# A change to a kernel

A Trainium2 kernel in raw Bass. Each change is traced through the code before it is run; then its result is given, and at the end why.

## The inputs

From the reference program:

~~~python
kernel_name = 'mk_adj_ffn_d1_adj_r2_54eb05'
~~~

The reference program's inputs, by name, type and shape:

~~~text
x: float32 [1354, 256]
adj: float32 [1354, 1354]
L0_gnn_Wq: float32 [256, 2048]
L0_gnn_Wk: float32 [256, 2048]
L0_gnn_Wv: float32 [256, 2048]
L0_gnn_Wout: float32 [2048, 256]
L0_ffn_Wg: float32 [256, 8]
L0_ffn_bg: float32 [8]
L0_ffn_W1: float32 [8, 256, 1024]
L0_ffn_b1: float32 [8, 1024]
L0_ffn_W2: float32 [8, 1024, 256]
L0_ffn_b2: float32 [8, 256]
~~~

## The kernel

This version passes the check below. Parts that the changes do not touch are left out, as marked.

~~~python
from contextlib import ExitStack
import concourse.bass as bass
from concourse import mybir
ALU = mybir.AluOpType
ACT = mybir.ActivationFunctionType
AX = mybir.AxisListType
F32 = mybir.dt.float32
F16 = mybir.dt.float16
I32 = mybir.dt.int32
U32 = mybir.dt.uint32
P = 128
N = 1354
D = 256
H = 8
E = 8
FF = 1024
DT = D // P
FT = FF // P
T = (N + P - 1) // P
TAIL = N - (T - 1) * P
TP = T // 2
NP = T * P
BLOCKS = (2 * N + E * (P - 1)) // P
CLASSES = (0, 2, 1, 3, 4, 5, 6, 7)
# ... lines 25 to 32 stand in the diff
EPS = 1e-5
S_X = 2.0 ** 8
S_W = 2.0 ** 9
S_Q = 2.0 ** 5
S_V = 2.0 ** 8
# ... lines 38 to 41 left out
S_ACC = S_V
# ... lines 43 to 47 left out
class Map:
    def __init__(self, arena):
        self.arena, self.at = arena, 0
    def take(self, cols, dt):
        size = 4 if dt in (F32, I32, U32) else 2
        view = self.arena[:, self.at // 2:(self.at + cols * size) // 2]
        self.at += cols * size
        return view if dt == F16 else view.bitcast(dt)
def build(nc, x, xp, adj, Wq, Wk, Wv, Wout, Wg, bg, W1, b1, W2, b2, out, w_split, yn_rows):
    with ExitStack() as ctx:
        def sb(name, shape, dt):
# ... lines 59 to 65 stand in the diff
        ident16 = sb("ident16", [P, P], F16)
        wscale = sb("wscale", [P, 1], F32)
        zero = sb("zero", [P, 1], F32)
        b1T = sb("b1T", [P, E * FT], F32)
        sums = sb("sums", [P, T], F32)
        rowmax = sb("rowmax", [P, T], F32)
        pool_credit = sb("pool_credit", [P, 1], F32)
        dve_credit = sb("dve_credit", [P, 2], F32)
        shift = sb("shift", [P, 1], F32)
# ... lines 75 to 80 stand in the diff
        rstd = sb("rstd", [P, T], F32)
# ... lines 82 to 94 stand in the diff
        vo = m.take(2 * T * D, F16).rearrange("p (s t d) -> p s t d", s=2, d=D)
        wo_s = m.take(2 * DT * D, F16).rearrange("p (s f n) -> p s f n", s=2, f=DT)
        wo_in = m.take(DT * D, F32).rearrange("p (f n) -> p f n", f=DT)
        at_bias = m.at
# ... lines 99 to 103 left out
        stage = m.take(3 * 1024, F32).rearrange("p (s n) -> p s n", s=3)
        assert m.at <= 2 * ARENA, m.at
        split_out = stage[:, 2, :].bitcast(F16).rearrange("p (s n) -> p s n", s=2)
        b1rows = logits[0:E * FT, 0:P]
        ROOM = 9
# ... lines 109 to 117 stand in the diff
        we_end = f.at
        w1_s = [we[:, :, 2048 * s:2048 * (s + 1)].rearrange("p e (f n) -> p e f n", f=DT) for s in range(2)]
        w2_s = [we[:, :, 4096 + 2048 * s:4096 + 2048 * (s + 1)].rearrange("p e (f n) -> p e f n", f=FT)
                for s in range(2)]
# ... lines 122 to 135 left out
        f.at = max(f.at, at_stage)
# ... lines 137 to 177 left out
        jexp = f.take(BLOCKS + 1, F32)
        jword = f.take(QUADS, F32)
        block_expert = f.take(QUADS, I32)
        assert f.at <= 2 * ARENA, f.at
# ... lines 182 to 187 stand in the diff
        H_BANK, Y_BANK = 1, 3
# ... lines 189 to 195 stand in the diff
            qk_done logits_done shift_ready exp_done p_hi p_lo turned_hi turned_lo av_hi_done av_done recip_ready norm_ready acc_done
            stage_free piece_loaded0 piece_loaded1 piece_hi piece_scaled piece_stored
            stats2_done meanvar2_done var2_done std2_done rstd2_done yn_ready ynsp_hi ynsp_lo ynT_done ynT_ready
            gate_in wg_hi wg_lo gate_done glog_ready top8_ready idx_ready idxf_ready gap_ready expgap_ready den_ready gate1_ready
# ... lines 200 to 211 left out
        assert N % 8 == 2 and CLASS_N[0] + CLASS_N[1] == CLASS_N[2] + CLASS_N[3]
        assert CLASS_N[4:8] == (N // 8,) * 4
        PAIR = (4, 0, 2) * 2 + (4, 0, 6, 2, 4, 6) + (6, 4, 6)
        def pair(k):
# ... lines 216 to 233 stand in the diff
        def sl(buf, t):
            return buf[:, bass.ds(t, 1), :].rearrange("p t n -> p (t n)")
        W1r = W1.rearrange("e k n -> (e k) n")
# ... lines 237 to 242 left out
        def token_rows(dram, view):
            left = N + P - NP
            return ((dram[0:NP, :].rearrange("(t p) d -> p t d", p=P), view), (dram[NP:N + P, :], view[0:left, 0, :]))
# ... lines 246 to 259 stand in the diff
            def expert_piece(n):
                e, q = n // 4, n % 4
                sp.wait_ge(s["stage_free"], n + 1)
                if q < 2:
                    src = W1r[e * D + q * P:e * D + (q + 1) * P, :]
                    dst = stage[:, q % 2, :]
                else:
                    src = W2r[e * FF + (q - 2) * 512:e * FF + (q - 1) * 512, :].rearrange("(f p) n -> p f n", p=P)
                    dst = stage[:, q % 2, :].rearrange("p (f n) -> p f n", n=D)
                sp.dma_start(dst, src).then_inc(s[f"piece_loaded{q % 2}"], 16)
            def turn(h, t):
                i = h * T + t
                sp.wait_ge(s["p_hi"], i + 1)
                if t < 2:
                    sp.wait_ge(s["proj_done"], GROUPS * (h + 1))
                else:
                    sp.wait_ge(s["av_hi_done"], i - 1)
                sp.dma_start_transpose(probT[:, i % 2, 0, :].rearrange("p (c n) -> p c n", n=P), prow[:, 0, :]).then_inc(s["turned_hi"], 16)
                sp.wait_ge(s["p_lo"], i + 1)
                if t >= 2:
# ... lines 280 to 291 stand in the diff
            sp.wait_ge(s["prob_pad"], 1)
            piece = 0
# ... lines 294 to 299 stand in the diff
                wout(h + 1)
                for _ in range(min(4, 4 * E - piece)):
                    expert_piece(piece)
                    piece += 1
            assert piece == 4 * E
            def expert_in(e):
                sp.dma_start(we[:, e, :].rearrange("p (k n) -> p k n", k=4), w_split[e * P:(e + 1) * P, :, :]).then_inc(expert_loaded[e], 16)
            def experts_in(es):
                for e in es:
                    sp.wait_ge(expert_loaded[e], 16)
                    sp.sem_inc(s["experts_ready"], 1)
            h = H - 1
            sp.wait_ge(s["proj_done"], GROUPS * h + 12)
            expert_in(0)
            for t in range(T):
                turn(h, t)
                if t == 2:
                    sp.wait_ge(s["piece_stored"], 16 * 4 * E)
                    sp.dma_start(wg_sb, Wg.rearrange("(f p) e -> p f e", p=P)).then_inc(s["gate_in"], 16)
                    sp.dma_start(bgbc, bg.partition_broadcast(P)).then_inc(s["gate_in"], 16)
            expert_in(1)
            expert_in(2)
            sp.wait_ge(s["qk_done"], T * H)
            expert_in(3)
            sp.wait_ge(s["acc_done"], T * H + 1)
            sp.dma_start(b2bc, b2.partition_broadcast(P)).then_inc(s["b2_loaded"], 16)
# ... lines 326 to 328 left out
            sp.wait_ge(s["mixed"], 16 * BLOCKS)
        @block.gpsimd
        def _(pool):
            gp = nc.gpsimd
            gp.memset(ident[:], 0.0).then_inc(s["consts_ready"], 1)
            pool.wait_ge(s["consts_ready"], 1)
            gp.affine_select(out=ident[:], in_=ident[:], compare_op=ALU.not_equal, fill=1.0, base=0,
                             pattern=[[-1, P]], channel_multiplier=1).then_inc(s["consts_ready"], 1)
            pool.wait_ge(s["consts_ready"], 2)
# ... lines 338 to 372 stand in the diff
            gp.iota(ids_i[:, 0:T], pattern=[[P, T]], base=1, channel_multiplier=1).then_inc(s["route_ints"], 1)
            gp.iota(ids_i[:, T:T + 1], pattern=[[1, 1]], base=N + 1, channel_multiplier=1).then_inc(s["route_ints"], 1)
            gp.memset(chosen, 0.0).then_inc(s["route_ints"], 1)
            gp.memset(rowok, 1.0).then_inc(s["route_ints"], 1)
            gp.memset(tri, 1.0).then_inc(s["route_ints"], 1)
            gp.memset(ones, 1.0).then_inc(s["route_consts"], 1)
            gp.memset(onesr, 1.0).then_inc(s["route_consts"], 1)
            pool.wait_ge(s["route_ints"], 7)
            gp.tensor_scalar(iota_f, iota_i, 1.0, None, ALU.mult).then_inc(s["route_consts"], 1)
            gp.tensor_scalar(jb_f, jb_i, 1.0, None, ALU.mult).then_inc(s["route_consts"], 1)
            gp.tensor_scalar(ids, ids_i, 1.0, None, ALU.mult).then_inc(s["route_consts"], 1)
# ... lines 384 to 388 left out
            gp.tensor_tensor(ids[:, 0:T], ids[:, 0:T], rowok[:, :, 0], ALU.mult).then_inc(s["route_consts"], 1)
            for k in range(2):
                pool.wait_ge(s["block_hot_ready"], k + 1)
                gp.tensor_tensor(block_id[:, k, :, :], block_hot[:, k, :, :],
                                 ids[:, 0:T].unsqueeze(2).to_broadcast([P, T, BLOCKS]), ALU.mult).then_inc(s["block_id_ready"], 1)
# ... lines 394 to 403 left out
            for j in range(BLOCKS):
# ... lines 405 to 413 left out
                gp.indirect_dma_start(out[:, :], bass.IndirectOffsetOnAxis(ap=token[:, j:j + 1], axis=0), yb[:, j % YR, :], None,
                                      compute_op=ALU.add).then_inc(s["mixed"], 16)
        @block.scalar
        def _(act):
            A = nc.scalar
            def copy(dst, src, scale):
                return A.activation(dst, src, ACT.Copy, scale=scale)
            def weights_hi(chunks):
# ... lines 422 to 436 stand in the diff
                if i > 0:
                    act.wait_ge(s["p_lo"], i)
                A.activation(prob[:, 0:N], logits, ACT.Exp, bias=shift[:], scale=1.0 / HALF,
                             accum_out=col(sums, t)).then_inc(s["exp_done"], 1)
            def probs_hi(h, t):
# ... lines 442 to 445 left out
                copy(prow[:, 0, 0:N], prob[:, 0:N], 1.0).then_inc(s["p_hi"], 1)
            def group(h, k):
                act.wait_ge(s["proj_done"], GROUPS * h + k + 1)
                dst, src, scale = group_io(k, 0)
                copy(dst, src, scale).then_inc(s["proj_hi"], 1)
            def bias_scaled(t):
                act.wait_ge(s["masks_made"], t + 1)
                copy(bias[:, t, :], bias[:, t, :], S_LOGIT / HALF).then_inc(s["masks_scaled"], 1)
            def head(h, first=False, last=False):
                if not first:
# ... lines 456 to 473 stand in the diff
                    bias_scaled(2)
                for t in range(1, T if last else T - 1):
                    probs(h, t)
# ... lines 477 to 482 stand in the diff
                if last:
                    act.wait_ge(s["var2_done"], 1)
# ... lines 485 to 491 stand in the diff
            head(H - 1, last=True)
            for t in range(T + 2):
                if t == 5:
                    act.wait_ge(s["var2_done"], 2)
                    A.activation(std[:, T - 1:T], std[:, T - 1:T], ACT.Sqrt).then_inc(s["std2_done"], 1)
                if t < T:
                    act.wait_ge(s["yn_ready"], t + 1)
                    copy(ynsp[:, t, 0, :], yn[:, t, :], S_X).then_inc(s["ynsp_hi"], 1)
                if t >= 2:
                    act.wait_ge(s["ynT_done"], t - 1)
                    copy(ynT[:, t - 2, :, :, :].rearrange("p s f n -> p (s f n)"), ynT_ps[(t - 2) % 4], 1.0).then_inc(s["ynT_ready"], 1)
                if t == T:
                    act.wait_ge(s["ynsp_lo"], T)
                    for rows, view in token_rows(yn_rows, ynsp.rearrange("p t s d -> p t (s d)")):
                        A.dma_start(rows, view).then_inc(s["yn_stored"], 16)
            A.activation(act_dummy[:, 1:2], zero[:], ACT.Exp)
            act.wait_ge(s["gap_ready"], 1)
            A.activation(expgap, gap, ACT.Exp).then_inc(s["expgap_ready"], 1)
            A.activation(act_dummy[:, 2:3], zero[:], ACT.Gelu)
            def gelu(j, e):
                for ft in range(FT):
                    if ft % 4 == 0:
                        act.wait_ge(s["ex_h"], 2 * j + ft // 4 + 1)
                        act.wait_ge(s["ex_h_lo"], 2 * j + ft // 4 + 1)
# ... lines 516 to 520 left out
            for rows, view in token_rows(out, acc[:, :, :]):
                A.dma_start(rows, view).then_inc(s["base_stored"], 16)
            act.wait_ge(s["block_expert_ready"], 1)
            gelu(0, experts_of(A, 0)[0])
            with act.Fori(0, QUADS) as i:
                e = experts_of(A, i)
                for u in range(4):
                    gelu(4 * i + u + 1, e[u + 1])
        @block.vector
# ... lines 530 to 536 stand in the diff
                    V.bn_aggr(meanvar[:, t, :], stats[:, t, :]).then_inc(s["meanvar%s_done" % tag], 1)
                dve.wait_ge(s["meanvar%s_done" % tag], b)
                V.tensor_scalar(std[:, a:b], meanvar[:, a:b, 1], eps, None, ALU.add).then_inc(s["var%s_done" % tag], 1)
            def row_scales(tag, a, b, n):
                dve.wait_ge(s["std%s_done" % tag], n)
                V.reciprocal(rstd[:, a:b], std[:, a:b]).then_inc(s["rstd%s_done" % tag], 1)
# ... lines 543 to 565 stand in the diff
                        dve.wait_ge(s["w_hi"], c + 1)
                        V.scalar_tensor_tensor(w_split_part(c, 1), w_in[c], S_W, w_split_part(c, 0), ALU.mult, ALU.subtract
                                               ).then_inc(s["w_lo"], 1)
            def row_logits(h, t):
# ... lines 570 to 574 left out
                V.tensor_tensor_reduce(logits, flat[:, 512 * S_BANK[t % 2]:512 * S_BANK[t % 2] + N], bias[:, t, :], HALF / S_LOGIT, -3.0e38,
                                       ALU.add, ALU.max, col(rowmax, t)).then_inc(s["logits_done"], 1)
            def row_shift(h, t):
                i = h * T + t
                dve.wait_ge(s["logits_done"], i + 1)
                V.tensor_scalar(shift[:], col(rowmax, t), -1.0 / HALF, LN_P, ALU.mult, ALU.add).then_inc(s["shift_ready"], 1)
# ... lines 581 to 593 left out
                V.scalar_tensor_tensor(acc[:, t, :], ps[:, O_BANK[t % 2], 0:D], norm[:], acc[:, t, :], ALU.mult, ALU.add).then_inc(s["acc_done"], 1)
            def mask_part(t):
                dve.wait_ge(adj_in[[a <= t < b for a, b in ADJ].index(True)], 16)
                if t == 0:
                    dve.wait_ge(s["w_lo"], 11)
                if t >= 2:
                    dve.wait_ge(s["masks_ready"], t - 1)
                V.tensor_scalar(masked[t % 2], bias[:, t, :], 0.0, S_LOGIT * MASKED, ALU.is_equal, ALU.mult).then_inc(s["masks_made"], 1)
            def expert_inputs(t):
                if t < T:
                    normalise(yn, acc, t).then_inc(s["yn_ready"], 1)
                if t >= 1:
                    dve.wait_ge(s["ynsp_hi"], t)
                    V.scalar_tensor_tensor(ynsp[:, t - 1, 1, :], yn[:, t - 1, :], S_X, ynsp[:, t - 1, 0, :],
                                           ALU.mult, ALU.subtract).then_inc(s["ynsp_lo"], 1)
            def group(h, k):
                dve.wait_ge(s["proj_hi"], GROUPS * h + k + 1)
                hi, src, scale = group_io(k, 0)
                lo, _, _ = group_io(k, 1)
                V.scalar_tensor_tensor(lo, src, scale, hi, ALU.mult, ALU.subtract).then_inc(s["proj_lo"], 1)
            def stats2(t):
                dve.wait_ge(s["acc_done"], T * (H - 1) + t + 2)
                row_stats("2", t)
            def head(h, first=False, last=False):
                if not first:
                    probs_lo(h - 1, T - 1)
                group(h, 0)
# ... lines 621 to 653 stand in the diff
                    row_shift(h, t)
                    if t >= 2:
# ... lines 656 to 661 stand in the diff
                            stats2(t - LAG)
                    if last and t == 8:
                        dve.wait_ge(s["wg_hi"], 1)
                        V.scalar_tensor_tensor(wg_s[:, 1, :, :], wg_sb, S_W, wg_s[:, 0, :, :], ALU.mult, ALU.subtract).then_inc(s["wg_lo"], 1)
                if last:
                    gather_rows(h, T - 3)
                    stats2(T - 3)
# ... lines 669 to 676 left out
                    dve.wait_ge(s["acc_done"], T * H + 1)
                    row_stats("2", T - 1)
                    row_vars("2", T - 1, T, EPS * S_ACC * S_ACC)
                    for t in range(5, T - 1):
                        expert_inputs(t)
                    row_scales("2", T - 1, T, 2)
# ... lines 683 to 694 stand in the diff
            head(H - 1, last=True)
            dve.wait_ge(s["gate_done"], 1)
            V.scalar_tensor_tensor(glog, glog_ps, 1.0 / (S_X * S_W), bgbc.unsqueeze(1).to_broadcast([P, T, E]),
                                   ALU.mult, ALU.add).then_inc(s["glog_ready"], 1)
# ... lines 699 to 702 left out
            V.tensor_tensor(gap, top8[:, :, 1], top8[:, :, 0], ALU.subtract).then_inc(s["gap_ready"], 1)
# ... lines 704 to 709 left out
            for k in range(2):
                V.tensor_tensor(one[:, k, :, :], iota_f[:, 0:E].unsqueeze(1).to_broadcast([P, T, E]),
                                idxf[:, :, k:k + 1].to_broadcast([P, T, E]), ALU.is_equal).then_inc(s["onehot_ready"], 1)
            dve.wait_ge(s["onehot_ready"], 2)
            V.tensor_tensor(chosen[:, 0:T, :], one[:, 0, :, :], one[:, 1, :, :], ALU.add).then_inc(s["chosen_ready"], 1)
# ... lines 715 to 760 left out
            for u in range(4, -1, -1):
                dst = block_expert[0:1, :] if u == 0 else jword[0:1, :]
# ... lines 763 to 787 left out
            def h_parts(j):
                for half in range(2):
                    src = hid[:, 512 * half:512 * (half + 1)]
# ... lines 791 to 819 left out
            for a in range(2):
                for k in range(2):
                    V.tensor_tensor(block_gate[:, a, k, :, :], block_hot[:, k, :, :],
                                    gate_s[:, a, k, :].unsqueeze(2).to_broadcast([P, T, BLOCKS]), ALU.mult).then_inc(s["block_gate_ready"], 1)
            V.scalar_tensor_tensor(acc[:, :, :], acc[:, :, :], 1.0 / S_ACC, yn, ALU.mult, ALU.add).then_inc(s["base_ready"], 1)
# ... lines 825 to 828 left out
            V.tensor_scalar(slot_gate, gate_ps, 1.0 / S_G, None, ALU.mult).then_inc(s["slot_gate_ready"], 1)
# ... lines 830 to 836 left out
        def _(pe):
            M = nc.tensor
            def three(dst, lhs, rhs, start, stop):
# ... lines 840 to 877 stand in the diff
                                     lambda c: xnT[:, c, ft, t0:t0 + n], ft == 0, ft == DT - 1)
                last.then_inc(s["proj_done"], 1)
            def project_out(h, k):
                pe.wait_ge(s["wo_free"], h + 2)
                pe.wait_ge(s["proj_lo"], GROUPS * h + (12 if k < 14 else 13))
                dst = pair(k)
                c0, n = PG[k - 12]
                for j in range(n):
                    at = (c0 + j) * P
# ... lines 887 to 890 left out
            def scores(h, t):
                if t == 0:
                    pe.wait_ge(s["proj_lo"], GROUPS * h + 10)
                elif t == 1:
                    pe.wait_ge(s["proj_lo"], GROUPS * h + 14)
                else:
                    pe.wait_ge(s["logits_done"], T * h + t - 1)
                for c, (c0, w) in enumerate(CH):
                    for ft in range(DT):
                        last = three(ps[:, S_BANK[t % 2] + c, 0:w], lambda a: qT[:, a, ft, t * P:(t + 1) * P],
                                     lambda b: kT[:, b, ft, c0:c0 + w], ft == 0, ft == DT - 1)
                last.then_inc(s["qk_done"], 1)
            def attend(h, t):
                i = h * T + t
                if t < 2:
                    pe.wait_ge(s["proj_lo"], GROUPS * (h + 1))
                    pe.wait_ge(s["acc_done"], 1)
                else:
                    pe.wait_ge(s["acc_done"], i)
# ... lines 910 to 912 left out
                for c, k in enumerate(rows):
                    for b in range(2):
                        last = M.matmul(out_ps, probT[0:k, i % 2, 0, c * P:(c + 1) * P], vo[0:k, b, c, :], start=c == 0 and b == 0, stop=False)
                last.then_inc(s["av_hi_done"], 1)
                pe.wait_ge(s["turned_lo"], 16 * (i + 1))
# ... lines 918 to 924 stand in the diff
                    project(h, 1)
                    attend(h - 1, T - 3)
                project(h, 2, first)
# ... lines 928 to 933 stand in the diff
                    attend(h - 1, T - 1)
                project(h, 6, first)
                for k in range(7, 12):
                    project(h, k, first)
                scores(h, 0)
                for k in range(12, 15):
                    project_out(h, k)
                for t in range(1, T):
# ... lines 942 to 949 stand in the diff
            for h in range(1, H):
                head(h)
            for t in range(T - LAG, T):
# ... lines 953 to 1067 left out
~~~

## The check

Each version is built for the chip and then run in the instruction-level simulator with its race detector on. The run must end, and the outputs must be finite and agree with the reference within bounds. A version can fail by a data race, a semaphore race, a deadlock, NaN or inf, wrong values, a read of memory that it has not written, or a refusal by the build. The simulator fills memory that was never written with NaN and refuses most reads of bytes that still belong to an earlier tile.

## Change 1, to the kernel above

~~~diff
--- before.py
+++ after.py
@@ -25,8 +25,11 @@
 CLASS_N = tuple((N - c + 7) // 8 for c in CLASSES)
 HALF_AT = (0, CLASS_N[0] + CLASS_N[1] + CLASS_N[2] + CLASS_N[3])
 QW = NP
+HR = N // 8 + 2
+HROWS = ((0, P), (1, HR - P))
+XW = 176
 CH = [(0, 512), (512, 512), (1024, N - 1024)]
-PG = [(0, 4), (4, 3), (7, T - 7)]
+PG = [(0, 3), (3, 4), (7, T - 7)]
 XR, YR = 4, 4
 QUADS = (BLOCKS - 1) // 4
 GROUPS = 15
@@ -59,7 +62,7 @@
             return ctx.enter_context(nc.sbuf_tensor(name, shape, dt))
         def sem(name):
             return ctx.enter_context(nc.semaphore(name))
-        ARENA = 198528 // 2
+        ARENA = 195328 // 2
         arena = sb("arena", [P, ARENA], F16)
         acc = sb("acc", [P, T, D], F32)
         ident = sb("ident", [P, P], F32)
@@ -75,6 +78,12 @@
         act_dummy = sb("act_dummy", [P, 3], F32)
         recip = sb("recip", [P, 1], F32)
         norm = sb("norm", [P, 1], F32)
+        xstats = sb("xstats", [P, 2, 6], F32)
+        xmeanvar = sb("xmeanvar", [P, 2, 2], F32)
+        xvar = sb("xvar", [P, 2], F32)
+        xrstd = sb("xrstd", [P, 2], F32)
+        xhalf = sb("xhalf", [P, 2], F32)
+        minus_half = sb("minus_half", [P, 2], F32)
         stats = sb("stats", [P, T, 6], F32)
         meanvar = sb("meanvar", [P, T, 2], F32)
         std = sb("std", [P, T], F32)
@@ -82,13 +91,10 @@
         m = Map(arena)
         wqkv = [m.take(2 * DT * H * D, F16).rearrange("p (s f n) -> p s f n", s=2, f=DT) for _ in range(3)]
         wk_s, wq_s, wv_s = wqkv
-        xnT = m.take(2 * DT * NP, F16).rearrange("p (s f n) -> p s f n", s=2, f=DT)
+        xnT = m.take(2 * DT * XW, F16).rearrange("p (s f n) -> p s f n", s=2, f=DT)
+        xh = m.take(2 * D, F32).rearrange("p (t d) -> p t d", d=D)
         kT = m.take(2 * DT * QW, F16).rearrange("p (s f n) -> p s f n", s=2, f=DT)
-        at_q = m.at
         qT = m.take(2 * DT * QW, F16).rearrange("p (s f n) -> p s f n", s=2, f=DT)
-        m2 = Map(arena)
-        m2.at = at_q
-        xn = m2.take(T * D, F32).rearrange("p (t d) -> p t d", d=D)
         v_or_probT = m.take(2 * DT * QW, F16)
         vT = v_or_probT.rearrange("p (s f n) -> p s f n", s=2, f=DT)
         probT = v_or_probT.rearrange("p (r s n) -> p r s n", r=2, s=2)
@@ -109,9 +115,9 @@
         late = T - -(-ROOM * 1024 // N)
         w_room = bias[:, late:T, :].rearrange("p t n -> p (t n)")
         w_in = [w_room[:, 1024 * c:1024 * (c + 1)] for c in range(ROOM)] + [stage[:, c, :] for c in range(3)]
-        POOL_CHUNK = 2
+        POOL_CHUNK = 7
         def w_split_part(c, part):
-            return wqkv[c // 4][:, part, c // 2 % 2, (c % 2) * 1024:(c % 2 + 1) * 1024]
+            return wqkv[c // 4][:, part, c % 2, (c // 2 % 2) * 1024:(c // 2 % 2 + 1) * 1024]
         masked = [stage.rearrange("p s n -> p (s n)")[:, N * r:N * (r + 1)] for r in range(2)]
         f = Map(arena)
         we = f.take(E * 8192, F16).rearrange("p (e n) -> p e n", e=E)
@@ -182,6 +188,8 @@
         ps = ctx.enter_context(nc.psum_tensor("ps", [P, 8, 512], F32))
         flat = ps[:, :, :].rearrange("p b n -> p (b n)")
         S_BANK = (0, 3)
+        xT_ps = [ps[:, b, 512 - HR:512] for b in (2, 5)]
+        xT_pair = ps[:, 2:6:3, 512 - HR:512]
         O_BANK = (6, 7)
         xt_bank = ps[:, 0, 0:D].bitcast(F16)
         ynT_ps = [ps[:, b, 0:D].bitcast(F16) for b in (4, 5, 1, 2)]
@@ -189,7 +197,7 @@
         glog_ps = ps[:, 3, 0:T * E].rearrange("p (t e) -> p t e", e=E)
         rank = ps[:, 7, 0:(T + 1) * E].rearrange("p (t e) -> p t e", e=E)
         token_ps, gate_ps = ps[:, 4, 0:BLOCKS], ps[:, 5, 0:BLOCKS]
-        names = """consts_ready x_tail_zero xp_loaded x_loaded0 x_loaded b1_loaded stats_done meanvar_done var_done std_done rstd_done
+        names = """consts_ready x_tail_zero xp_loaded x_loaded b1_loaded stats_done meanvar_done xmean_set half_set xvar_done guess_done square_done part_done half_done rstd_done
             xn_ready xT_done xT_hi xT_lo b1_done b1_ready w_hi w_lo w_scaled w_lo_pool
             tail_zero masks_made masks_scaled masks_ready pads_ready prob_pad
             wo_free wo_loaded wo_hi proj_done proj_hi proj_lo
@@ -216,18 +224,19 @@
             b = PAIR[k]
             return ps[:, b:b + 2, :].rearrange("p b (j n) -> p (b j) n", j=2)
         def class_out(k, j):
-            first = CLASS_N[4 * (k % 2) + 2 * (j // 2)]
+            half = k // 2 % 2
+            first = CLASS_N[4 * half + 2 * (j // 2)]
             at = first * (j % 2)
-            return ps[:, PAIR[k] + j // 2, at:at + CLASS_N[4 * (k % 2) + j]]
+            return ps[:, PAIR[k] + j // 2, at:at + CLASS_N[4 * half + j]]
         def group_io(k, part):
             if k >= 12:
                 a, n = PG[k - 12]
                 return vo[:, part, a:a + n, :], pair(k)[:, 0:n, :], S_V / (S_Q * S_W)
             buf, q = (kT, qT, vT)[k // 4], k % 4
-            half = q % 2
+            half = q // 2
             n = CLASS_N[4 * half] + CLASS_N[4 * half + 1]
             at = HALF_AT[half]
-            dst = buf[:, part, q // 2, at:at + 2 * n].rearrange("p (b n) -> p b n", b=2)
+            dst = buf[:, part, q % 2, at:at + 2 * n].rearrange("p (b n) -> p b n", b=2)
             return dst, ps[:, PAIR[k]:PAIR[k] + 2, 0:n], S_Q / (S_X * S_W)
         def col(buf, t):
             return buf[:, bass.ds(t, 1)]
@@ -246,14 +255,18 @@
         block = ctx.enter_context(nc.Block())
         @block.sync
         def _(sp):
-            sp.wait_ge(s["x_tail_zero"], 1)
-            sp.dma_start(xn[:, 0:TP, :], x[0:TP * P, :].rearrange("(t p) d -> p t d", p=P)).then_inc(s["x_loaded0"], 16)
-            sp.dma_start(xn[:, TP:T - 1, :], x[TP * P:(T - 1) * P, :].rearrange("(t p) d -> p t d", p=P)).then_inc(s["x_loaded"], 16)
-            sp.dma_start(xn[0:TAIL, T - 1, :], x[(T - 1) * P:N, :]).then_inc(s["x_loaded"], 16)
-            sp.dma_start(b1rows, b1.rearrange("e (f p) -> (e f) p", p=P)).then_inc(s["b1_loaded"], 16)
+            def rows_in(h):
+                if h > 0:
+                    sp.wait_ge(s["xT_done"], h)
+                r0 = N // 8 * h
+                for t, k in HROWS:
+                    sp.dma_start(xh[0:k, t, :], x[r0 + t * P:r0 + t * P + k, :]).then_inc(s["x_loaded"], 16)
+            rows_in(0)
             for c in range(12):
-                w, ft, half = (Wk, Wq, Wv)[c // 4], c // 2 % 2, c % 2
+                w, ft, half = (Wk, Wq, Wv)[c // 4], c % 2, c // 2 % 2
                 sp.dma_start(w_in[c], w[ft * P:(ft + 1) * P, half * 1024:(half + 1) * 1024]).then_inc(w_loaded[c], 16)
+                if c == 3:
+                    sp.dma_start(b1rows, b1.rearrange("e (f p) -> (e f) p", p=P)).then_inc(s["b1_loaded"], 16)
             def wout(h):
                 sp.wait_ge(s["wo_free"], h + 1)
                 sp.dma_start(wo_in, Wout[bass.ds(h * D, D), :].rearrange("(f p) n -> p f n", p=P)).then_inc(s["wo_loaded"], 16)
@@ -280,12 +293,14 @@
                     sp.wait_ge(s["av_done"], i - 1)
                 sp.dma_start_transpose(probT[:, i % 2, 1, :].rearrange("p (c n) -> p c n", n=P), prow[:, 1, :]).then_inc(s["turned_lo"], 16)
             wout(0)
-            sp.dma_start(acc[:, 0:T - 1, :], xp[0:(T - 1) * P, :].rearrange("(t p) d -> p t d", p=P)).then_inc(s["xp_loaded"], 16)
-            sp.wait_ge(s["x_tail_zero"], 2)
-            sp.dma_start(acc[0:TAIL, T - 1, :], xp[(T - 1) * P:N, :]).then_inc(s["xp_loaded"], 16)
             for k, (a, b) in enumerate(ADJ[0:3]):
                 if k == 2:
+                    rows_in(1)
+                    sp.dma_start(acc[:, 0:T - 1, :], xp[0:(T - 1) * P, :].rearrange("(t p) d -> p t d", p=P)).then_inc(s["xp_loaded"], 16)
+                    sp.wait_ge(s["x_tail_zero"], 1)
+                    sp.dma_start(acc[0:TAIL, T - 1, :], xp[(T - 1) * P:N, :]).then_inc(s["xp_loaded"], 16)
                     sp.wait_ge(s["w_lo"], ROOM - 1)
+                    sp.wait_ge(s["w_lo_pool"], 1)
                 sp.dma_start(bias[:, a:b, :], adj[a * P:b * P, :].rearrange("(t p) n -> p t n", p=P)).then_inc(adj_in[k], 16)
             sp.wait_ge(s["tail_zero"], 1)
             sp.dma_start(bias[0:TAIL, T - 1, :], adj[(T - 1) * P:N, :]).then_inc(adj_in[3], 16)
@@ -294,6 +309,8 @@
             for h in range(H - 1):
                 for t in range(T):
                     turn(h, t)
+                    if t == 8 and h < H - 2:
+                        rows_in(h + 2)
                     if t == 5 and h > 0:
                         expert_piece(piece)
                         piece += 1
@@ -338,35 +355,54 @@
             gp.tensor_scalar(ident16[:], ident[:], 1.0, None, ALU.mult).then_inc(s["consts_ready"], 1)
             gp.memset(wscale[:], S_W).then_inc(s["consts_ready"], 1)
             gp.memset(zero[:], 0.0).then_inc(s["consts_ready"], 1)
+            def rows_guess(h):
+                pool.wait_ge(s["xvar_done"], h + 1)
+                gp.tensor_tensor(xrstd[:], xvar[:], minus_half[:], ALU.pow).then_inc(s["guess_done"], 1)
+            gp.memset(minus_half[:], -0.5).then_inc(s["half_set"], 1)
+            pool.wait_ge(s["half_set"], 1)
             gp.memset(prow[:, :, N:NP], 0.0).then_inc(s["prob_pad"], 1)
+            gp.memset(qT[:, :, :, N:QW], 0.0).then_inc(s["pads_ready"], 1)
+            gp.memset(vT[:, :, :, N:QW], 0.0).then_inc(s["pads_ready"], 1)
+            rows_guess(0)
             pool.wait_ge(s["consts_ready"], 5)
             pool.wait_ge(s["w_hi"], POOL_CHUNK + 1)
             gp.tensor_tensor(w_in[POOL_CHUNK], w_in[POOL_CHUNK], wscale[:].to_broadcast([P, 1024]), ALU.mult).then_inc(s["w_scaled"], 1)
             pool.wait_ge(s["w_scaled"], 1)
             gp.tensor_tensor(w_split_part(POOL_CHUNK, 1), w_in[POOL_CHUNK], w_split_part(POOL_CHUNK, 0), ALU.subtract).then_inc(s["w_lo_pool"], 1)
             pool.wait_ge(s["w_lo"], ROOM - 1)
+            pool.wait_ge(s["w_lo_pool"], 1)
             gp.memset(bias[:, T - 1, :], 0.0).then_inc(s["tail_zero"], 1)
             for t in range(T):
                 pool.wait_ge(s["masks_scaled"], t + 1)
                 gp.tensor_tensor(bias[:, t, :], bias[:, t, :], masked[t % 2], ALU.add).then_inc(s["masks_ready"], 1)
+                if t == 6:
+                    rows_guess(1)
             pool.wait_ge(s["masks_ready"], T)
             pool.wait_ge(s["consts_ready"], 5)
             gp.memset(pool_credit[:], 0.0).then_inc(s["stage_free"], 2)
-            with pool.Fori(0, E) as e:
-                for q in range(4):
-                    n = e * 4 + q
-                    src = stage[:, q % 2, :]
-                    pool.wait_ge(s[f"piece_loaded{q % 2}"], 32 * e + 16 * (q // 2) + 16)
-                    gp.tensor_tensor(src, src, wscale[:].to_broadcast([P, 1024]), ALU.mult).then_inc(s["piece_scaled"], 1)
-                    pool.wait_ge(s["piece_scaled"], n + 1)
-                    gp.tensor_tensor(split_out[:, 0, :], src, zero[:].to_broadcast([P, 1024]), ALU.add).then_inc(s["piece_hi"], 1)
-                    pool.wait_ge(s["piece_hi"], n + 1)
-                    gp.tensor_tensor(split_out[:, 1, :], src, split_out[:, 0, :], ALU.subtract).then_inc(s["stage_free"], 1)
-                    pool.wait_ge(s["stage_free"], n + 3)
-                    a, c = 2 * (q // 2), (q % 2) * 1024
-                    dst = w_split[bass.ds(e * P, P), a:a + 2, c:c + 1024]
-                    gp.dma_start(dst, split_out).then_inc(s["piece_stored"], 16)
-                    pool.wait_ge(s["piece_stored"], 16 * n + 16)
+            def split_piece(n):
+                e, q = n // 4, n % 4
+                src = stage[:, q % 2, :]
+                pool.wait_ge(s[f"piece_loaded{q % 2}"], 16 * (n // 2) + 16)
+                gp.tensor_tensor(src, src, wscale[:].to_broadcast([P, 1024]), ALU.mult).then_inc(s["piece_scaled"], 1)
+                pool.wait_ge(s["piece_scaled"], n + 1)
+                gp.tensor_tensor(split_out[:, 0, :], src, zero[:].to_broadcast([P, 1024]), ALU.add).then_inc(s["piece_hi"], 1)
+                pool.wait_ge(s["piece_hi"], n + 1)
+                gp.tensor_tensor(split_out[:, 1, :], src, split_out[:, 0, :], ALU.subtract).then_inc(s["stage_free"], 1)
+                pool.wait_ge(s["stage_free"], n + 3)
+                a, c = 2 * (q // 2), (q % 2) * 1024
+                gp.dma_start(w_split[e * P:(e + 1) * P, a:a + 2, c:c + 1024], split_out).then_inc(s["piece_stored"], 16)
+                pool.wait_ge(s["piece_stored"], 16 * n + 16)
+            piece = 0
+            for h in range(H - 1):
+                if h > 0:
+                    rows_guess(h + 1)
+                    split_piece(piece)
+                    piece += 1
+                for _ in range(min(4, 4 * E - piece)):
+                    split_piece(piece)
+                    piece += 1
+            assert piece == 4 * E
             pool.wait_ge(s["piece_stored"], 16 * 4 * E)
             gp.iota(iota_i, pattern=[[1, P]], base=0, channel_multiplier=0).then_inc(s["route_ints"], 1)
             gp.iota(jb_i, pattern=[[P, BLOCKS + 1]], base=0, channel_multiplier=0).then_inc(s["route_ints"], 1)
@@ -422,15 +458,9 @@
                 for c in chunks:
                     act.wait_ge(w_loaded[c], 16)
                     copy(w_split_part(c, 0), w_in[c], S_W).then_inc(s["w_hi"], 1)
-            weights_hi(range(2))
-            act.wait_ge(s["var_done"], 1)
-            A.activation(std[:], std[:], ACT.Sqrt).then_inc(s["std_done"], 1)
-            weights_hi(range(2, 4))
-            for k in range(TP + 1):
-                w = 2 * P if k < TP else P
-                act.wait_ge(s["xT_done"], k + 1)
-                copy(xnT[:, 0, :, 2 * P * k:2 * P * k + w], ps[:, k, 0:2 * w].rearrange("p (f n) -> p f n", f=DT), S_X
-                     ).then_inc(s["xT_hi"], 1)
+            def rows_hi(h):
+                act.wait_ge(s["xT_done"], h + 1)
+                copy(xnT[:, 0, :, 0:HR], xT_pair, S_X).then_inc(s["xT_hi"], 1)
             def probs(h, t):
                 i = h * T + t
                 act.wait_ge(s["shift_ready"], i + 1)
@@ -456,18 +486,18 @@
                     probs(h - 1, T - 1)
                     probs_hi(h - 1, T - 1)
                 for k in range(8):
-                    if k == 4 and first:
-                        weights_hi(range(8, 12))
                     group(h, k)
-                    if k == 5 and first:
-                        bias_scaled(0)
-                        bias_scaled(1)
+                    if k % 2 == 1 and first:
+                        weights_hi(range(k + 3, k + 5))
                 act.wait_ge(s["wo_loaded"], 16 * h + 16)
                 copy(wo_s[:, 0, :, :], wo_in, S_W).then_inc(s["wo_hi"], 1)
                 for k in range(8, 12):
+                    if first and k in (9, 11):
+                        bias_scaled(k // 2 - 4)
                     group(h, k)
+                group(h, 12)
                 probs(h, 0)
-                for k in range(12, GROUPS):
+                for k in range(13, GROUPS):
                     group(h, k)
                 probs_hi(h, 0)
                 if first:
@@ -477,6 +507,8 @@
                     probs_hi(h, t)
                     if first and t + 2 < T:
                         bias_scaled(t + 2)
+                    if t == 7 and not last:
+                        rows_hi(h + 1)
                     if last and t == 6:
                         act.wait_ge(s["gate_in"], 32)
                         copy(wg_s[:, 0, :, :], wg_sb, S_W).then_inc(s["wg_hi"], 1)
@@ -485,7 +517,9 @@
                     A.activation(std[:, 0:T - 1], std[:, 0:T - 1], ACT.Sqrt).then_inc(s["std2_done"], 1)
             act.wait_ge(s["consts_ready"], 5)
             A.activation(act_dummy[:, 0:1], zero[:], ACT.Exp)
-            weights_hi(range(4, 8))
+            weights_hi(range(2))
+            rows_hi(0)
+            weights_hi(range(2, 4))
             head(0, first=True)
             for h in range(1, H - 1):
                 head(h)
@@ -530,7 +564,7 @@
         def _(dve):
             V = nc.vector
             def row_stats(tag, t):
-                return V.bn_stats(stats[:, t, :], (acc if tag else xn)[:, t, :]).then_inc(s["stats%s_done" % tag], 1)
+                return V.bn_stats(stats[:, t, :], acc[:, t, :]).then_inc(s["stats%s_done" % tag], 1)
             def row_vars(tag, a, b, eps):
                 dve.wait_ge(s["stats%s_done" % tag], b)
                 for t in range(a, b):
@@ -543,23 +577,37 @@
                 dve.wait_ge(s["rstd%s_done" % tag], n)
             def normalise(dst, src, t):
                 return V.tensor_scalar(dst[:, t, :], src[:, t, :], meanvar[:, t, 0:1], rstd[:, t:t + 1], ALU.subtract, ALU.mult)
-            V.memset(xn[:, T - 1, :], 0.0).then_inc(s["x_tail_zero"], 1)
+            def rows_scale(h):
+                dve.wait_ge(s["x_loaded"], 32 * (h + 1))
+                for t, k in HROWS:
+                    V.bn_stats(xstats[0:k, t, :], xh[0:k, t, :]).then_inc(s["stats_done"], 1)
+                dve.wait_ge(s["stats_done"], 2 * h + 2)
+                for t, k in HROWS:
+                    V.bn_aggr(xmeanvar[0:k, t, :], xstats[0:k, t, :]).then_inc(s["meanvar_done"], 1)
+                dve.wait_ge(s["meanvar_done"], 2 * h + 2)
+                V.tensor_scalar(xvar[:], xmeanvar[:, :, 1], EPS, None, ALU.add).then_inc(s["xvar_done"], 1)
+                dve.wait_ge(s["xvar_done"], h + 1)
+                dve.wait_ge(s["guess_done"], h + 1)
+                V.tensor_tensor(xhalf[:], xrstd[:], xrstd[:], ALU.mult).then_inc(s["square_done"], 1)
+                dve.wait_ge(s["square_done"], h + 1)
+                V.tensor_tensor(xhalf[:], xhalf[:], xvar[:], ALU.mult).then_inc(s["part_done"], 1)
+                dve.wait_ge(s["part_done"], h + 1)
+                V.tensor_scalar(xhalf[:], xhalf[:], -0.5, 1.5, ALU.mult, ALU.add).then_inc(s["half_done"], 1)
+                dve.wait_ge(s["half_done"], h + 1)
+                V.tensor_tensor(xrstd[:], xrstd[:], xhalf[:], ALU.mult).then_inc(s["rstd_done"], 1)
+            def rows_normal(h):
+                dve.wait_ge(s["rstd_done"], h + 1)
+                for t, k in HROWS:
+                    V.tensor_scalar(xh[0:k, t, :], xh[0:k, t, :], xmeanvar[0:k, t, 0:1], xrstd[0:k, t:t + 1], ALU.subtract, ALU.mult
+                                    ).then_inc(s["xn_ready"], 1)
+            def rows_lo(h):
+                dve.wait_ge(s["xT_hi"], h + 1)
+                V.scalar_tensor_tensor(xnT[:, 1, :, 0:HR], xT_pair, S_X, xnT[:, 0, :, 0:HR], ALU.mult, ALU.subtract).then_inc(s["xT_lo"], 1)
+            V.memset(xmeanvar[:], 1.0).then_inc(s["xmean_set"], 1)
             V.memset(acc[:, T - 1, :], 0.0).then_inc(s["x_tail_zero"], 1)
-            for t in range(T):
-                if t == 0:
-                    dve.wait_ge(s["x_loaded0"], 16)
-                if t == TP:
-                    dve.wait_ge(s["x_loaded"], 32)
-                row_stats("", t)
-            row_vars("", 0, T, EPS)
-            row_scales("", 0, T, 1)
-            for t in range(T):
-                normalise(xn, xn, t).then_inc(s["xn_ready"], 1)
-            for k in range(TP + 1):
-                w = 2 * P if k < TP else P
-                dve.wait_ge(s["xT_hi"], k + 1)
-                V.scalar_tensor_tensor(xnT[:, 1, :, 2 * P * k:2 * P * k + w], ps[:, k, 0:2 * w].rearrange("p (f n) -> p f n", f=DT),
-                                       S_X, xnT[:, 0, :, 2 * P * k:2 * P * k + w], ALU.mult, ALU.subtract).then_inc(s["xT_lo"], 1)
+            dve.wait_ge(s["xmean_set"], 1)
+            rows_scale(0)
+            rows_normal(0)
             def weights_lo(chunks):
                 for c in chunks:
                     if c != POOL_CHUNK:
@@ -621,33 +669,39 @@
                 group(h, 1)
                 if not first:
                     gather_rows(h - 1, T - 3)
+                else:
+                    weights_lo(range(4, 6))
                 group(h, 2)
                 group(h, 3)
                 if not first:
                     gather_rows(h - 1, T - 2)
-                if first:
-                    weights_lo(range(8, 12))
+                else:
+                    weights_lo(range(6, 8))
+                    dve.wait_ge(s["b1_done"], 1)
+                    V.tensor_copy(b1T[:], ps[:, 6, 0:E * FT]).then_inc(s["b1_ready"], 1)
                 group(h, 4)
                 group(h, 5)
                 if not first:
                     gather_rows(h - 1, T - 1)
-                if first:
-                    mask_part(0)
-                    mask_part(1)
+                else:
+                    weights_lo(range(8, 10))
                 group(h, 6)
                 group(h, 7)
+                if first:
+                    weights_lo(range(10, 12))
+                    mask_part(0)
                 dve.wait_ge(s["wo_hi"], h + 1)
                 V.scalar_tensor_tensor(wo_s[:, 1, :, :], wo_in, S_W, wo_s[:, 0, :, :], ALU.mult, ALU.subtract).then_inc(s["wo_free"], 1)
                 for k in range(8, 12):
                     group(h, k)
+                    if first and k == 9:
+                        mask_part(1)
                 row_logits(h, 0)
                 row_shift(h, 0)
                 for k in range(12, GROUPS):
                     group(h, k)
                 if first:
                     mask_part(2)
-                    dve.wait_ge(s["xp_loaded"], 32)
-                    V.tensor_scalar(acc[:, :, :], acc[:, :, :], S_ACC, None, ALU.mult).then_inc(s["acc_done"], 1)
                 probs_lo(h, 0)
                 for t in range(1, T):
                     row_logits(h, t)
@@ -656,6 +710,16 @@
                         probs_lo(h, t - 1)
                     if first and t + 2 < T:
                         mask_part(t + 2)
+                    if first and t == 2:
+                        dve.wait_ge(s["xp_loaded"], 32)
+                        V.tensor_scalar(acc[:, :, :], acc[:, :, :], S_ACC, None, ALU.mult).then_inc(s["acc_done"], 1)
+                    if not last:
+                        if t == 4:
+                            rows_scale(h + 1)
+                        if t == 5:
+                            rows_normal(h + 1)
+                        if t == 8:
+                            rows_lo(h + 1)
                     if t >= LAG:
                         gather_rows(h, t - LAG)
                         if last:
@@ -683,12 +747,9 @@
                     for t in range(T - 1, T + 1):
                         expert_inputs(t)
             V.memset(dve_credit[:, 0:1], 0.0).then_inc(s["wo_free"], 1)
-            weights_lo(range(4))
-            dve.wait_ge(s["b1_done"], 1)
-            V.tensor_copy(b1T[:], ps[:, 6, 0:E * FT]).then_inc(s["b1_ready"], 1)
-            V.memset(qT[:, :, :, N:QW], 0.0).then_inc(s["pads_ready"], 1)
-            V.memset(vT[:, :, :, N:QW], 0.0).then_inc(s["pads_ready"], 1)
-            weights_lo(range(4, 8))
+            weights_lo(range(2))
+            rows_lo(0)
+            weights_lo(range(2, 4))
             head(0, first=True)
             for h in range(1, H - 1):
                 head(h)
@@ -840,38 +901,40 @@
                 for n, (a, b) in enumerate(((0, 0), (0, 1), (1, 0))):
                     last = M.matmul(dst, lhs(a), rhs(b), start=start and n == 0, stop=stop and n == 2)
                 return last
-            def transposed(src, ready, done):
-                for k in range(TP + 1):
-                    tiles = 2 if k < TP else 1
-                    for j in range(tiles):
-                        pe.wait_ge(ready, 2 * k + j + 1)
-                        for ft in range(DT):
-                            last = M.transpose(ps[:, k, (ft * tiles + j) * P:(ft * tiles + j + 1) * P],
-                                               src[:, 2 * k + j, ft * P:(ft + 1) * P], ident[:])
-                    last.then_inc(done, 1)
+            def rows_turned(h):
+                for t, k in HROWS:
+                    pe.wait_ge(s["xn_ready"], 2 * h + t + 1)
+                    for ft in range(DT):
+                        last = M.transpose(xT_ps[ft][:, t * P:t * P + k], xh[0:k, t, ft * P:(ft + 1) * P], ident[0:k, 0:k])
+                last.then_inc(s["xT_done"], 1)
             pe.wait_ge(s["consts_ready"], 3)
-            transposed(xn, s["xn_ready"], s["xT_done"])
-            pe.wait_ge(s["b1_loaded"], 16)
-            M.transpose(ps[:, 6, 0:E * FT], b1rows, ident[0:E * FT, 0:E * FT]).then_inc(s["b1_done"], 1)
+            rows_turned(0)
             def project(h, k, first=False):
-                w, dst_dt, half = (wk_s, wq_s, wv_s)[k // 4], k // 2 % 2, k % 2
-                if first and k % 4 == 0:
-                    pe.wait_ge(s["w_lo"], k + 3)
-                    pe.wait_ge(s["w_lo_pool"], 1)
+                w, dst_dt, half = (wk_s, wq_s, wv_s)[k // 4], k % 2, k // 2 % 2
+                if k == 0:
+                    pe.wait_ge(s["xT_lo"], h + 1)
+                if first and k % 2 == 0:
+                    pe.wait_ge(s["w_lo"], k + 2 - (POOL_CHUNK < k + 2))
+                    if POOL_CHUNK // 2 == k // 2:
+                        pe.wait_ge(s["w_lo_pool"], 1)
                 if k == 0 and not first:
                     pe.wait_ge(s["logits_done"], T * h - 1)
                 elif k in (1, 2) and not first:
                     pe.wait_ge(s["logits_done"], T * h)
                 elif 3 <= k < 8:
                     pe.wait_ge(s["proj_lo"], GROUPS * h + k - 2)
-                elif k == 8 and not first:
-                    pe.wait_ge(s["acc_done"], T * h + 1)
+                elif k == 8:
+                    if first:
+                        pe.wait_ge(s["b1_ready"], 1)
+                    else:
+                        pe.wait_ge(s["acc_done"], T * h + 1)
                 elif k in (9, 10):
                     pe.wait_ge(s["proj_lo"], GROUPS * h + k - 3)
                 elif k == 11:
                     pe.wait_ge(s["proj_lo"], GROUPS * h + 9)
                 for j in range(4):
                     b, t0 = class_block(h, CLASSES[4 * half + j])
+                    t0 -= N // 8 * h
                     n = CLASS_N[4 * half + j]
                     for ft in range(DT):
                         last = three(class_out(k, j), lambda a: w[:, a, ft, b * D + dst_dt * P:b * D + (dst_dt + 1) * P],
@@ -918,7 +981,6 @@
                 for c, k in enumerate(rows):
                     last = M.matmul(out_ps, probT[0:k, i % 2, 1, c * P:(c + 1) * P], vo[0:k, 0, c, :], start=False, stop=c == T - 1)
                 last.then_inc(s["av_done"], 1)
-            pe.wait_ge(s["xT_lo"], TP + 1)
             def head(h, first=False):
                 if not first:
                     project(h, 0)
@@ -928,6 +990,9 @@
                 project(h, 3, first)
                 if not first:
                     attend(h - 1, T - 2)
+                else:
+                    pe.wait_ge(s["b1_loaded"], 16)
+                    M.transpose(ps[:, 6, 0:E * FT], b1rows, ident[0:E * FT, 0:E * FT]).then_inc(s["b1_done"], 1)
                 project(h, 4, first)
                 project(h, 5, first)
                 if not first:
@@ -942,8 +1007,9 @@
                     scores(h, t)
                     if t >= LAG:
                         attend(h, t - LAG)
+                    if t == 6 and h < H - 1:
+                        rows_turned(h + 1)
             project(0, 0, True)
-            pe.wait_ge(s["b1_ready"], 1)
             pe.wait_ge(s["pads_ready"], 2)
             project(0, 1, True)
             head(0, first=True)
~~~

### Trace

1. Hunks in order.
- Constants: HR=171, HROWS=((0,128),(1,43)), XW=176, PG=(0,3),(3,4),(7,4).
- Arena 198528 → 195328 bytes. Six small buffers are added; xnT shrinks, xh is added, and xn over qT is removed.
- POOL_CHUNK=7; chunk, half and ft orders are swapped in `w_split_part`, `class_out`, `group_io` and `project`.
- xT moves to banks 2 and 5, columns 341:512.
- SP: `rows_in`; b1 and xp loads move. Pool: `rows_guess`, pads, `split_piece` unrolled.
- ACT and DVE: `rows_hi`, `rows_scale`, `rows_normal`, `rows_lo`, with weights and masks interleaved. PE: `rows_turned`, new waits, b1 transpose moved.

2. Row window. N//8=169. Head 7 loads rows 1183..1353, which ends exactly at N. Its flat range is 7·1354..10831, so its tokens are 1184..1353 and its local indices are 1..170. Head 0 uses 0..169. All lie below HR=171, so `t0 -= N // 8 * h` stays inside the written columns, subject to the unseen `class_block`.

3. Partial tile. Are partitions 43..127 of tile 1 read unwritten? bn_stats, bn_aggr and normalise use `[0:k]`. `xvar` reads all partitions, but `V.memset(xmeanvar[:], 1.0)` with `xmean_set` covers them. The transpose takes `xh[0:k]` with `ident[0:k, 0:k]` and fills 128+43=171 columns. Nothing unwritten is read here.

4. Scale chain. Pool pow waits for xvar_done h+1 and half_set; DVE waits for guess_done h+1 and then runs one Newton step, with a semaphore between dependent operations. Does Pool overwrite xrstd while `rows_normal(h)` reads it? The next xvar needs x_loaded of h+1, which SP issues after xT_done, which follows both xn_ready increments. That chain orders it. Variance plus EPS is positive, so pow gives no NaN.

5. x_loaded shares one semaphore. `rows_in(1)` waits for xT_done 1, which lies behind DVE's wait for 32. Later pairs follow the same pattern, so two batches are never in flight together and full counts are unambiguous.

6. Weights. Chunk c has ft=c%2 and half=c//2%2. Projection k=0 needs chunks 0,1: w_lo ≥ 2. k=4 needs chunks 4,5: w_lo ≥ 6. k=6 needs chunks 6,7: 8-1=7 plus w_lo_pool. k=8 needs w_lo ≥ 9 and k=10 needs 11. ACT supplies chunks 4,5 after group 1, 6,7 after group 3, 8,9 after 5 and 10,11 after 7; DVE follows that order. Pool chunk 7 waits for w_hi 8. The adjacency load over w_room waits for w_lo 8 (0..6 and 8) plus the Pool semaphore. No stale weight is reachable.

7. Masks and first head. DVE `mask_part(0)` comes after group 7 and waits for w_lo 11. ACT scales it before group 9; mask 1 is made after DVE group 9 and scaled before ACT group 11. Pool reaches `rows_guess(1)` after mask 6. DVE makes mask 6 at t=4 just before `rows_scale(1)`, and ACT reaches `bias_scaled(6)` on shift 4. No cycle.

8. Pool pieces. SP loads 4, then 5 per head: 4, 9, 14, 19, 24, 29, 32. Pool consumes the same counts. Before guess h+1 it needs only pieces loaded by the end of head h-1. Piece n waits for 16·(n//2)+16 on its parity: 16, 16, 32, ..., 256 for n=31. SP's piece n waits for stage_free n+1, reached after piece n-2. The guess for head 7 happens at h=6. No hang.

9. Middle head. DVE normalises at t=5, PE transposes at t=6, ACT drains at t=7, DVE drains at t=8, and PE's next `project(h+1, 0)` waits for xT_lo h+2. SP's `rows_in(h+2)` at t=8 waits for an xT_done already reachable. Each stage looks only backwards, so this terminates.

10. PSUM addresses. Scores use columns 0:330 of banks 2 and 5; projections end at column 339. xT begins at 341, so bytes are disjoint. `project_out` k=13 uses whole 256-column slots in banks 4,5, but only before the head's rows_turned and after its xT reads. A score's start flag in the same bank clears bits, not data, as the Trainium skill (PSUM) states, so completed transposes survive.

11. Is the bank itself shared without order? PE's transpose waits for xn_ready, issued after logits 5, so bank 5 is quiet. Bank 2 can be under `row_logits(h,6)` on DVE, which waits only for scores 6. ACT's `rows_hi` reads banks 2 and 5 while PE may write scores 8 or 9, which wait for logits and not xT_hi. Nothing printed orders these. The Trainium skill's PSUM page makes such bank-and-quadrant overlap a collision on silicon even at disjoint columns. The bytes never overlap, so an address-based detector finds no pair; one that compares banks would stop here. This stays open.

12. b1. The transpose into bank 6 follows project 3; DVE copies after b1_done, and `project(0, 8)` on banks 6,7 waits for b1_ready. The removed early wait is replaced.

13. acc. The tail memset comes before `x_tail_zero` 1; scaling waits for xp_loaded 32 at t=2, and attends still wait for acc_done 1. Pool pads no longer alias xn, and PE waits for pads_ready 2.

14. Space and late aliasing. m loses 11264-1408-2048=7808 bytes against 3200 taken from the arena. Expert 3 covers 49152..65536, now holding xnT, xh, kT and the start of qT. It waits for qk_done T·H, so all are dead. The placement of later f views and the loads of later experts are left out.

15. Counts, windows and waits close. The riskiest access is xT in banks 2 and 5 beside scores: columns 341:512 against 0:330 and 0:339 keep the data intact, while only bank exclusion remains unproved. The forecast is a narrow pass, with a bank conflict the main alternative.

Verdict before the run: it passes the check (chance of passing: 57 in 100).

### Result

The version failed with a data race.

~~~text
PsumBankConflict: PSUM bank conflict (core 0): DVE READ(ps) and the earlier PE WRITE(ps) both use PSUM bank 2, partitions 0-31, and nothing orders them: the earlier instruction is PE instruction #618 and engine DVE is only synchronized with PE instructions through #584.
Prior Instruction I-5978 :  PE Matmult wait:S[xn_ready]>=3 out=[dt.float32@ps_set+1365:[[4096, 128], [1, 128]]] in=[dt.float32@ident_set:[[128, 128], [1, 128]], dt.float32@arena_set+12640:[[48832, 128], [1, 128]]] start_tensor_calc=True stop_tensor_calc=True is_transpose=True tile_size=(128, 128) tile_position=(0, 0) 
Current Instruction I-2877 : DVE TENSOR_TENSOR_REDUCE_ADD_MAX wait:S[exp_done]>=6 out=[dt.float32@arena_set+40334:[[48832, 128], [1, 1354]], dt.float32@rowmax_set+6:[[11, 128], [1, 1]]] in=[dt.float32@ps_set:[[4096, 128], [1, 1354]], dt.float32@arena_set+33564:[[48832, 128], [1, 1354]], -300000000000000000000000000000000000000, 0.000030517578125] isa_opcode=174 verify=True op_name=TENSOR_TENSOR_REDUCE_ADD_MAX rd1_en=True subdim=0 shape=CustomDveShape.TTSS imm2=0.0 row=1 perf_max=0 stateful=False 
~~~

## Trying a fix

Step 11 found it. PE #618, the first transpose of `rows_turned(1)` (`xn_ready` >= 3), writes bank 2 while DVE's `row_logits(0, 6)` (`exp_done` >= 6) reads it; DVE is synchronized only through #584. Its open `rows_hi` and `rows_lo` overlaps with later scores need the same exclusion.

~~~diff
--- before.py
+++ after.py
@@ -508,5 +508,5 @@
                     if first and t + 2 < T:
                         bias_scaled(t + 2)
-                    if t == 7 and not last:
+                    if t == 6 and not last:
                         rows_hi(h + 1)
                     if last and t == 6:
@@ -719,5 +719,5 @@
                         if t == 5:
                             rows_normal(h + 1)
-                        if t == 8:
+                        if t == 6:
                             rows_lo(h + 1)
                     if t >= LAG:
@@ -1009,5 +1009,7 @@
                         attend(h, t - LAG)
                     if t == 6 and h < H - 1:
+                        pe.wait_ge(s["logits_done"], T * h + t + 1)
                         rows_turned(h + 1)
+                        pe.wait_ge(s["xT_lo"], h + 2)
             project(0, 0, True)
             pe.wait_ge(s["pads_ready"], 2)
~~~

Waiting for logits 6 frees banks 2 and 5 before the transposes; waiting for `xT_lo` finishes both drains before scores 7. The drains move to t = 6, since logits 7 need scores 7 and would otherwise deadlock. ACT's `probs_hi(h, 6)` likely needs only turns through 5, hence attend 3, which PE issues first. Remaining risks are a left-out wait that closes a cycle and a later fault hidden by this early stop. Chance of passing: 77 in 100.

The patched version passed the check.

The run confirms the cause and the new order in the simulator; the patched version was not run on a chip. The patch cures the fault. It gives up the overlap of the transposes and scores 7 with `row_logits(h, 6)`, the overlap of the two drains with later scores, and the change's drain places at t = 7 and t = 8. The `xT_lo` wait could equally open `scores(h, 7)`. "Its open `rows_hi` and `rows_lo` overlaps": step 11 names only `rows_hi`. The forecast's `probs_hi` claim is a guess at left-out lines, marked "likely".

## Why change 1 failed

The deciding rule, in the message and in the Trainium skill's PSUM page, is that different engines may not share a bank and 32-partition quadrant unordered. A chip could be harmed when the accesses overlap: the page measures `PSUM_COLLISION`, status 1004 and wrong data for colliding readers, even at disjoint columns. The kernel before change 1 issued its x transposes ahead of all scores, so this overlap was absent.

The trace in hindsight. Step 11 named the very pair: "Bank 2 can be under `row_logits(h,6)` on DVE, which waits only for scores 6." It then left the matter open because "an address-based detector finds no pair", though the same step noted that a detector which compares banks would stop here, and step 15 forecast a pass. Step 10's disjoint columns settle data bytes only.

Step 11's second fault is also real in the printed order: `rows_hi` at t = 7 reads banks 2 and 5, while `scores(h, 8)` and `scores(h, 9)` wait only for `logits_done`. Step 11 omitted further overlaps. ACT's `rows_hi` may read bank 2 while DVE's `row_logits(h, 8)`, which comes before `rows_lo` and its wait for `xT_hi`, reads banks 0 to 2. DVE's `rows_lo` at t = 8 may read bank 5 while PE writes it in `scores(h, 9)`. The printed waits also leave both drains unordered with the write of bank 2 in `scores(h, 10)`, which waits for logits 8 and not for `xT_lo`. The patched version removes all of these: both drains end before PE issues scores 7. None of them was reported by the failing run, which stopped at the first pair.

To carry over. When a change puts a second buffer into unused columns of a PSUM bank, list every access by another engine to that bank in the same 32-partition quadrants and find the wait that orders each pair; disjoint columns do not close it.
